# Image tower: window attention, selective scan and routed expert layers

A Trainium2 kernel in raw Bass, and a series of changes to it. Each change is traced through the code, then its result is given.

The kernel walks 16 chunks of 1024 pixels, each in 32 slots, and in mid-run works on several chunks in different stages: attention, preparation of the scan inputs, the scan, and the experts. The sync engine loads and spreads rows, and the tensor engine does matmuls and transposes into six of the eight PSUM banks. The scalar engine does table functions and bank copies, the vector engine multiplies, scans and reduces, and gpsimd does SBUF arithmetic. In the scan, `xd` (8 slots) is multiplied by the B rows in `b_ps`, scanned into `hs` (4 slots), weighted into `hc` (8 slots) and collected in `y_ps`, with `state` carrying the last column onward. Ordering is by explicit semaphores: a `Signal` counts a fixed number of increments per chunk, and a `Use` pairs a `filled` and a `drained` count for each use of a bank.

## The inputs

The reference program's inputs, by name, type and shape:

~~~text
x: float32 [4, 64, 64, 64]
L0_tok_qkv_w: float32 [192, 64]
L0_tok_qkv_b: float32 [192]
L0_tok_proj_w: float32 [64, 64]
L0_tok_proj_b: float32 [64]
L0_attn_norm_w: float32 [64]
L0_attn_in_proj_w: float32 [256, 64]
L0_attn_conv_w: float32 [128, 1, 4]
L0_attn_conv_b: float32 [128]
L0_attn_A_log: float32 [128, 16]
L0_attn_projB_w: float32 [16, 128]
L0_attn_projC_w: float32 [16, 128]
L0_attn_projDelta_w: float32 [128, 128]
L0_attn_projDelta_b: float32 [128]
L0_attn_D: float32 [128]
L0_attn_out_proj_w: float32 [64, 128]
L0_ffn_router_w1: float32 [64, 32]
L0_ffn_router_b1: float32 [32]
L0_ffn_router_w2: float32 [32, 6]
L0_ffn_router_b2: float32 [6]
L0_ffn_expert_w1: float32 [6, 64, 64]
L0_ffn_expert_b1: float32 [6, 64]
L0_ffn_expert_w2: float32 [6, 64, 64]
L0_ffn_expert_b2: float32 [6, 64]
L0_ffn_expert_w3: float32 [6, 64, 64]
L0_ffn_expert_b3: float32 [6, 64]
~~~

## The kernel

This version passes the check below. Parts that the changes do not touch are left out, as marked.

~~~python
from contextlib import ExitStack
import numpy as np
import concourse.bass as bass
from concourse import mybir
F32 = mybir.dt.float32
F32R = mybir.dt.float32r
BF16 = mybir.dt.bfloat16
ALU = mybir.AluOpType
ACT = mybir.ActivationFunctionType
X_AXIS = mybir.AxisListType.X
B, IMG, C = 4, 64, 64
HEADS, HD, WIN = 8, 8, 8
L = IMG * IMG
CH = 1024
NCH = B * L // CH
PER_IMAGE = L // CH
BAND = 512
NW = IMG // WIN
DI, NS, TAPS = 128, 16, 4
GD = 128 // NS
NU = DI // GD
E, EP, RH = 6, 3, 32
LN_EPS = 1e-5
RMS_EPS = 1.1920929e-07
SCALE = HD ** -0.5
ROOT = C ** -0.5
KEPT = [("ident", 128), ("wq", 128), ("wq2", 128), ("wk", 128), ("wk2", 128), ("wv", 128), ("bias_qk", 4),
# ... lines 28 to 32 left out
ONCE = [("bv_rep", 128), ("wp_row", 64), ("normw", 1), ("conv_in", 128), ("conv_tap", 256), ("z_in", 128),
        ("d_skip", 1), ("a_log", NU), ("rb1", 1), ("rw2", E)]
APART = [("eb3", NW * C)]
PACKED = KEPT + ONCE + APART
SELECT = [("unit_sel", 8 * 128), ("w_sel", EP * 128)]
def columns(plan):
    at, out = 0, {}
    for name, n in plan:
        out[name] = (at, at + n)
        at += n
    return out, at
COL, N_PACKED = columns(PACKED)
SEL, N_SELECT = columns(SELECT)
N_KEPT = sum(n for _, n in KEPT)
N_ONCE = sum(n for _, n in ONCE)
A_USES = [("xT", 0), ("k", 1), ("q", 0), ("k2", 1), ("q2", 0), ("v0", 0), ("v1", 1), ("S0", 0), ("S1", 0)]
# ... lines 49 to 51 left out
B_USES = [(n, int(n == "z1")) for n in ("n0", "n1", "conv0", "conv1", "z0", "z1", "d0", "d1", "c0", "c1")]
PAIRED = (0, 3, 1, 4, 2, 5)
W_USES = [(f"wb_{_j}", 0) for _j in PAIRED]
G_USES = [(f"{_n}_{_e}", 0) for _e in range(EP) for _n in ("h1", "h2")]
F_USES = [(n, 0) for n in ("mo", "fT", "r", "lg", "h1_0", "h2_0", "h1_1", "h2_1", "h1_2", "h2_2", "wT", "outT", "out")]
LAYERS = ("h1_0", "h2_0", "h1_1", "h2_1", "h1_2", "h2_2")
LAYERS_PE = {15 + _i: _n for _i, _n in enumerate(LAYERS)}
LAYERS_ACT = {16 + _i: _n for _i, _n in enumerate(LAYERS)}
SLOTS = 2 * NU
AT = {"S": [9 + 2 * _w for _w in range(NW)], "max": [11 + 2 * _w for _w in range(NW)],
      "T": [12 + 2 * _w for _w in range(NW)], "P": [13 + 2 * _w for _w in range(NW)]}
class Signal:
    def __init__(self, sem, per):
        self.sem, self.per = sem, per
    def at(self, chunk, k):
        return max(chunk * self.per + k, 0)
class Use:
    def __init__(self, bank, filled, drained, index):
        self.bank, self.index = bank, index
        self.fills, self.drains = filled, drained
        self.filled, self.drained = filled.sem, drained.sem
    def opens(self, chunk):
        return self.drains.at(chunk, self.index)
    def full(self, chunk):
        return self.fills.at(chunk, self.index + 1)
    def empty(self, chunk):
        return self.drains.at(chunk, self.index + 1)
def tower(nc, x, packed, select, out):
    with ExitStack() as ctx:
        def sb(name, shape, dt=F32):
            return ctx.enter_context(nc.sbuf_tensor(name, shape, dt))
        def sem(name):
            return ctx.enter_context(nc.semaphore(name))
        def sig(name, per):
            return Signal(sem(name), per)
        psum = [ctx.enter_context(nc.psum_tensor(f"bank{i}", [128, 512], F32)) for i in range(8)]
# ... lines 88 to 94 left out
        A = bank_uses("a", A_USES, 4)
        Bk = bank_uses("b", B_USES, 6)
        W = bank_uses("w", W_USES, 6)
        G = bank_uses("g", G_USES, 6)
        F = bank_uses("f", F_USES, 7)
        delta_dram = nc.dram_tensor("delta_rows", (NCH * DI, CH), F32).ap()
        xdel_dram = nc.dram_tensor("xdel_rows", (NCH * DI, CH), F32).ap()
# ... lines 102 to 132 left out
        xnT = sb("xnT", [128, 3 + CH])
        xz = sb("xz", [128, 2, 4, BAND])
        delta, ex_d, ln_d, xdel = (sb(n, [128, CH]) for n in ("delta", "ex_d", "ln_d", "xdel"))
        c_rep = sb("c_rep", [128, CH])
        dl = sb("dl", [128, 4, BAND])
        xd = sb("xd", [128, 8, BAND])
        hs = sb("hs", [128, 4, BAND])
        hc = sb("hc", [128, 8, BAND])
        state = sb("state", [128, NU])
        y_gated = sb("y_gated", [128, NW, 2, 64])
        h1 = sb("h1", [128, NW, C])
        fcen = sb("fcen", [128, NW, C])
        fsq = sb("fsq", [128, NW, C])
# ... lines 146 to 161 left out
        def col(name, a=0, b=None):
            lo, hi = COL[name]
            lo2, hi2 = lo + a, hi if b is None else lo + b
            if lo >= N_KEPT:
                return once[:, lo2 - N_KEPT:hi2 - N_KEPT]
            return wts[:, lo2:hi2]
        def rows(name, n, a=0, b=None):
            return col(name, a, b)[0:n]
# ... lines 170 to 185 left out
        soft_pool = sig("soft_pool", 8)
        kept = sig("kept", 32)
        dl_in = [sig(f"dl_in{i}", SLOTS // 4 * 16) for i in range(4)]
        xd_in = [sig(f"xd_in{i}", SLOTS // 8 * 16) for i in range(8)]
        b_full = sig("b_full", 2)
        decayed = sig("decayed", SLOTS)
        injected = sig("injected", SLOTS)
        scanned = sig("scanned", SLOTS)
        weighted = sig("weighted", SLOTS)
        stated = sig("stated", SLOTS // 2)
        y_quads = sig("y_quads", 8)
        gated = sig("gated", 2)
        skipped = sig("skipped", 2)
# ... lines 199 to 204 left out
        stored = sig("stored", 16 * 16)
        def past(k):
            return k >= 0
        def group(n):
            u = n % NU
            return 4 * (u % 4) + u // 4
        def has(k):
            return 0 <= k < NCH
        def ahead(c, n, k):
            at = (c, n + k) if n + k < SLOTS else (c + 1, n + k - SLOTS)
            return at if has(at[0]) else None
        def attention_at(c, n):
            return (c + 3, n - 8) if n >= 8 else (c + 2, n + 24)
        def run(eng, body):
            for c in range(-3, NCH + 2):
                body(c, c % 2)
        block = ctx.enter_context(nc.Block())
        @block.sync
        def _(sp):
            def load(k):
                if past(k - 1):
                    sp.wait_ge(A["xT"].filled, A["xT"].full(k - 1))
                src = x[bass.ts(k, 2 * WIN), :, :].rearrange("(t i) j h -> (i j) t h", i=2)
                for half in range(2):
# ... lines 229 to 232 left out
            def spread_delta(k, n):
                if n >= 4 or past(k - 1):
                    sp.wait_ge(decayed.sem, decayed.at(k, n - 3))
                sp.dma_start(dl[:, n % 4, :], rows_of(delta_dram, k, group(n), n // NU)).then_inc(dl_in[n % 4].sem, 16)
            def spread_xdel(k, n):
                if n == 0:
                    sp.wait_ge(kept.sem, kept.at(k, 32))
                elif n >= 8 or past(k - 1):
                    sp.wait_ge(scanned.sem, scanned.at(k, n - 7))
                sp.dma_start(xd[:, n % 8, :], rows_of(xdel_dram, k, group(n), n // NU)).then_inc(xd_in[n % 8].sem, 16)
            def heads(k, first, last):
                if first == 0:
# ... lines 245 to 303 left out
            for half in range(2):
                p = slice(RH * half, RH * half + RH)
                sp.dma_start(rb1_2[p, :], packed[0:RH, bias:bias + 1], allow_slow_non_contiguous=True).then_inc(placed, 16)
            sp.wait_ge(setup_dve, 2)
            for half in range(2):
# ... lines 309 to 317 left out
                lo, hi = COL["eb2"]
                sp.dma_start(eb2_x[p, :], packed[other, lo:hi], allow_slow_non_contiguous=True).then_inc(placed, 16)
                lo, hi = COL["rw2"]
            run(sp, body)
            sp.wait_ge(stored.sem, stored.at(NCH - 1, 256))
        @block.tensor
        def _(pe):
            ident = col("ident")
            def turn(to, src, unit, waits):
                if waits:
                    return pe.matmul(to, src, unit, start=True, stop=True)
                return pe.transpose(to, src, unit)
            def spread_b(k, q, h):
                if h == 0:
                    pe.wait_ge(silu_ready.sem, silu_ready.at(k, 1))
                if h or past(k - 1):
                    pe.wait_ge(injected.sem, injected.at(k, NU * h))
                pe.matmul(b_ps[:, :], col("wb"), xz[:, q, h, :], start=True, stop=True).then_inc(b_full.sem, 1)
            def collect(k, q, quad):
                h, i = quad // 4, quad % 4
                if i == 0:
                    pe.wait_ge(skipped.sem, skipped.at(k, h + 1))
                for g in range(4):
                    n = 4 * quad + g
                    pe.wait_ge(weighted.sem, weighted.at(k, n + 1))
                    last = pe.matmul(y_ps[32 * g:32 * g + 32, :], col("y_sel", 32 * i, 32 * i + 32), hc[:, n % 8, :],
                                     start=False, stop=True, skip_group_check=True)
                last.then_inc(y_quads.sem, 1)
            def fill(use, k):
                if use.index or past(k - 1):
                    pe.wait_ge(use.drained, use.opens(k))
            def keys_queries(k, names, weights):
                uses = [A[name] for name in names]
                for use in uses:
                    fill(use, k)
                if names[0] == "k":
                    pe.wait_ge(A["xT"].drained, A["xT"].empty(k))
                for crossed, use in enumerate(uses):
                    for half in range(2):
                        p, to = slice(64 * half, 64 * half + 64), 64 * (half ^ crossed)
                        last = pe.matmul(use.bank[to:to + 64, :], col(weights[crossed], 64 * half, 64 * half + 64)[p], xT[p, :],
                                         start=True, stop=True)
                    last.then_inc(use.filled, 1)
# ... lines 361 to 364 left out
                    keys_queries(k, ("k2", "q2"), ("wk2", "wq2"))
                if s in AT["T"]:
                    turned(k, AT["T"].index(s))
                if s in AT["P"]:
                    values(k, AT["P"].index(s))
            def attend(k, s):
                if s == 0:
                    use = A["xT"]
                    fill(use, k)
                    pe.wait_ge(x_in.sem, x_in.at(k, 32))
                    for i in range(4):
                        last = turn(use.bank[:, 128 * i:128 * i + 128], xin[:, 2 * i:2 * i + 2, :], ident, i == 0)
                    last.then_inc(use.filled, 1)
                for v in range(2):
                    if s == 5 + v:
                        use = A[f"v{v}"]
                        fill(use, k)
                        for i in range(4):
                            w = 4 * v + i
                            for half in range(2):
                                last = pe.matmul(use.bank[64 * half:64 * half + 64, 64 * i:64 * i + 64],
                                                 xT[:, 64 * w:64 * w + 64], col("wv", 64 * half, 64 * half + 64),
                                                 start=True, stop=True)
                        last.then_inc(use.filled, 1)
                if s in AT["S"]:
                    scores(k, AT["S"].index(s))
                if s == 30:
                    use = A["oT"]
                    fill(use, k)
                    pe.wait_ge(att_ready.sem, att_ready.at(k, 1))
                    for i in range(4):
                        last = pe.transpose(use.bank[:, 128 * i:128 * i + 128], att[:, 2 * i:2 * i + 2, :], ident)
                    last.then_inc(use.filled, 1)
                if s == 31:
                    use = A["proj"]
                    fill(use, k)
                    pe.wait_ge(A["oT"].drained, A["oT"].empty(k))
                    for i in range(4):
                        last = pe.matmul(use.bank[:, 128 * i:128 * i + 128], attT[:, 128 * i:128 * i + 128], col("wp"),
                                         start=True, stop=True)
                    last.then_inc(use.filled, 1)
            def scores(k, w):
                use = A[f"S{w}"]
                fill(use, k)
                if w == 0:
                    pe.wait_ge(heads_in.sem, heads_in.at(k, 160))
                    pe.wait_ge(heads_act.sem, heads_act.at(k, HEADS // 2))
                pe.matmul(use.bank[:, :], q_diag[:, w, :], k_heads[:, w, :, :], start=True, stop=True)\
                  .then_inc(use.filled, 1)
# ... lines 414 to 423 left out
            def values(k, w):
                if w == 0:
                    pe.wait_ge(A["v1"].drained, A["v1"].empty(k))
                    pe.wait_ge(A["v0"].drained, A["v0"].empty(k))
                pe.wait_ge(A[f"T{w}"].drained, A[f"T{w}"].empty(k))
                use = A[f"P{w}"]
                fill(use, k)
                for hp in range(4):
                    for par in range(2):
                        last = pe.matmul(use.bank[64 * par:64 * par + 64, 18 * hp:18 * hp + 18],
                                         probsT[:, w % 2, 128 * hp + 64 * par:128 * hp + 64 * par + 64],
                                         v_diag[:, w, 4 * par + hp, :], start=True, stop=True)
                last.then_inc(use.filled, 1)
            def prepare(k, q, n):
# ... lines 438 to 445 left out
                for h in range(2):
# ... lines 447 to 454 left out
                    if n == 6:
                        use = Bk[f"z{h}"]
                        p = slice(64 * h, 64 * h + 64)
                        fill(use, k)
                        if h == 1 and past(k - 2):
                            pe.wait_ge(F["mo"].drained, F["mo"].empty(k - 2))
                        pe.matmul(use.bank[:, :], z_w[p, :], xnT[p, 2 + h + at:2 + h + at + BAND], start=True, stop=True)\
                          .then_inc(use.filled, 1)
                    if n == 10 + h:
                        pe.wait_ge(silu_ready.sem, silu_ready.at(k, 1))
                        from_x(k, q, f"d{h}", "wdelta", h)
                if n == 22:
                    if past(k - 2):
                        pe.wait_ge(G["h2_2"].drained, G["h2_2"].empty(k - 2))
                    from_x(k, q, "c0", "wc", 0)
            def from_x(k, q, name, wt, h):
                use = Bk[name]
                fill(use, k)
                pe.matmul(use.bank[:, :], col(wt), xz[:, q, h, :], start=True, stop=True).then_inc(use.filled, 1)
            def second(k, q, n):
                if n == 0:
                    if past(k - 2):
                        pe.wait_ge(W["wb_5"].drained, W["wb_5"].empty(k - 2))
                    from_x(k, q, "c1", "wc", 1)
            def experts(k, n):
                if n == 4:
                    use = F["mo"]
                    fill(use, k)
                    pe.wait_ge(gated.sem, gated.at(k, 2))
                    for w in range(NW):
                        last = pe.matmul(use.bank[:, C * w:C * w + C], y_gated[:, w, :, :], col("w_out"),
                                         start=True, stop=True)
                    last.then_inc(use.filled, 1)
                if n == 12:
                    use = F["fT"]
                    fill(use, k)
                    if has(k + 2):
                        pe.wait_ge(Bk["z1"].drained, Bk["z1"].empty(k + 2))
                    pe.wait_ge(ln2_pool.sem, ln2_pool.at(k, 7))
                    for i in range(4):
                        last = pe.transpose(use.bank[:, 128 * i:128 * i + 128], fn[:, 2 * i:2 * i + 2, :], ident)
                    last.then_inc(use.filled, 1)
                if n == 13:
                    use = F["r"]
                    fill(use, k)
                    pe.matmul(use.bank[0:2 * RH, :], col("rw1"), fT[:, :], start=True, stop=True).then_inc(use.filled, 1)
                if n == 14:
                    use = F["lg"]
                    fill(use, k)
                    for i in range(4):
                        last = pe.matmul(use.bank[:, 2 * E * i:2 * E * i + 2 * E], rh[:, 128 * i:128 * i + 128],
                                         rw2_2[:, :], start=True, stop=True)
                    last.then_inc(use.filled, 1)
                if n == 23:
                    use = F["wT"]
                    fill(use, k)
                    pe.wait_ge(route_pool.sem, route_pool.at(k, 13))
                    for i in range(4):
                        last = pe.transpose(use.bank[0:4 * E, 128 * i:128 * i + 128],
                                            w_parts[:, 2 * i:2 * i + 2, :, :].bitcast(F32), ident)
                    last.then_inc(use.filled, 1)
                if n == 26:
                    use = F["outT"]
                    fill(use, k)
                    for s in range(2):
                        pe.matmul(use.bank[64 * s:64 * s + 64, :], eb3_2[:, s, :], wT[:, :].bitcast(F32),
                                  start=True, stop=True)
                for e, slot in enumerate((27, 29, 31)):
                    if n == slot:
                        layer3(k, e)
                if n == SLOTS + 2:
                    use = F["out"]
                    fill(use, k)
                    for i in range(4):
                        last = pe.transpose(use.bank[:, 128 * i:128 * i + 128], outT[:, 128 * i:128 * i + 128], ident)
                    last.then_inc(use.filled, 1)
            def weights(k, n, before, chunk):
                if 24 <= n < 24 + 2 * EP:
# ... lines 533 to 535 left out
                    if n == 24:
                        pe.wait_ge(before.drained, before.empty(chunk))
                        pe.wait_ge(F["wT"].drained, F["wT"].empty(k))
                    pe.matmul(use.bank[:, :], w_sel[:, j, :], wT[:, :], start=True, stop=True)\
                      .then_inc(use.filled, 1)
# ... lines 541 to 548 left out
            def layer1(k, e, before):
# ... lines 550 to 552 left out
                if e == 0 and before:
                    pe.wait_ge(before[0].drained, before[0].empty(before[1]))
                for s, use in enumerate(uses):
                    p, at = slice(64 * s, 64 * s + 64), 128 * (EP * s + e)
# ... lines 557 to 568 left out
            def layer3(k, e):
                use = F["outT"]
                pe.wait_ge(W[f"wb_{e + EP}"].drained, W[f"wb_{e + EP}"].empty(k))
                for s in range(2):
                    w3 = ew3_x[:, C * e:C * e + C] if s else col("ew3", C * e, C * e + C)
                    last = pe.matmul(use.bank[64 * s:64 * s + 64, :], w3, ew[:, EP * s + e, :],
                                     start=False, stop=True, skip_group_check=True)
                if e == EP - 1:
                    last.then_inc(use.filled, 1)
# ... lines 578 to 616 left out
        def _(act):
            def tables(name):
                act.preload_act_table_set(name)
            def copy(out_, in_):
                return act.activation(out_, in_, ACT.Copy)
# ... lines 622 to 641 left out
            def attend(k, s):
                if s == 0:
                    use = A["xT"]
                    act.wait_ge(use.filled, use.full(k))
                    copy(xT[:, :].rearrange("p (w i j) -> p w i j", w=NW, i=WIN),
                         use.bank[:, :].rearrange("p (i w j) -> p w i j", w=NW, i=WIN)).then_inc(use.drained, 1)
                for v in range(2):
                    if s == 5 + v:
                        use = A[f"v{v}"]
                        act.wait_ge(use.filled, use.full(k))
                        for half in range(2):
                            p = slice(64 * half, 64 * half + 64)
                            last = copy(v_diag[p, 4 * v:4 * v + 4, :, 9 * half:9 * half + 8],
                                        use.bank[p, 0:256].rearrange("p (w g c) -> p w g c", w=4, g=8))
                        last.then_inc(use.drained, 1)
                if s == 30:
                    use = A["oT"]
                    act.wait_ge(use.filled, use.full(k))
                    copy(attT[:, :], use.bank[:, :]).then_inc(use.drained, 1)
# ... lines 661 to 676 left out
            def prepare(k, q, n):
# ... lines 678 to 696 left out
                for h in range(2):
# ... lines 698 to 704 left out
                    if n == 6 + h:
                        use = Bk[f"z{h}"]
                        act.wait_ge(use.filled, use.full(k))
                        copy(xz[:, q, 2 + h, :], use.bank[:, :]).then_inc(use.drained, 1)
                if n == 8:
                    tables("silu_and_others")
                    act.wait_ge(Bk["z1"].drained, Bk["z1"].empty(k))
                    act.activation(xz[:, q, :, :], xz[:, q, :, :], ACT.Silu).then_inc(silu_ready.sem, 1)
                    tables("natural_log_exp_and_others")
                for h in range(2):
                    if n == 10 + h:
                        use = Bk[f"d{h}"]
                        at = slice(BAND * h, BAND * h + BAND)
                        act.wait_ge(use.filled, use.full(k))
                        if h == 0 and past(k - 1):
                            act.wait_ge(soft_pool.sem, soft_pool.at(k - 1, 8))
# ... lines 721 to 723 left out
                if n == 12:
                    act.wait_ge(Bk["d1"].drained, Bk["d1"].empty(k))
                    act.activation(ex_d[:, :], ex_d[:, :], ACT.Exp, scale=-1.0).then_inc(soft_act.sem, 1)
                    act.wait_ge(soft_act.sem, soft_act.at(k, 1))
                    act.activation(ln_d[:, :], ex_d[:, :], ACT.Ln, bias=1.0).then_inc(soft_act.sem, 1)
                if n == 22:
                    rep(k, "c0", 0)
            def second(k, q, n):
                if n == 1:
                    rep(k, "c1", 1)
                if n in (4, 20):
                    skip(k, q, n // 20)
            def skip(k, q, h):
                if h or past(k - 1):
                    act.wait_ge(gated.sem, gated.at(k, h))
                else:
                    act.wait_ge(opened, 1)
                act.activation(y_ps[:, :], xz[:, q, h, :], ACT.Identity, scale=d_col[:, :]).then_inc(skipped.sem, 1)
            def rep(k, name, h):
                use = Bk[name]
                act.wait_ge(use.filled, use.full(k))
                if past(k - 1):
                    act.wait_ge(weighted.sem, weighted.at(k - 1, NU * h + NU))
                copy(c_rep[:, BAND * h:BAND * h + BAND], use.bank[:, :]).then_inc(use.drained, 1)
            def experts(k, n):
                if n == 7:
                    act.wait_ge(ln2_pool.sem, ln2_pool.at(k, 2))
                    act.activation(fsq[:, :, :], fcen[:, :, :], ACT.Square, scale=ROOT).then_inc(ln2_act.sem, 1)
                if n == 9:
                    act.wait_ge(ln2_dve.sem, ln2_dve.at(k, 2))
                    inv_root(k, st_f, 2, 0, 3, 4, ln2_act, 2)
                if n == 12:
                    use = F["fT"]
                    act.wait_ge(use.filled, use.full(k))
                    copy(fT[:, :], use.bank[:, :]).then_inc(use.drained, 1)
                if n == 13:
                    use = F["r"]
                    act.wait_ge(use.filled, use.full(k))
                    act.activation(rh[:, :], use.bank[0:2 * RH, :], ACT.Relu, bias=rb1_2[:, :]).then_inc(use.drained, 1)
                if n == 16:
                    act.wait_ge(route_pool.sem, route_pool.at(k, 1))
                    act.activation(rt[:, 2, :, :], rt[:, 1, :, :], ACT.Exp).then_inc(route_act.sem, 1)
                if n == 21:
                    act.wait_ge(route_pool.sem, route_pool.at(k, 6))
                    act.activation(st_f[:, 14, :], st_f[:, 13, :], ACT.Exp).then_inc(route_act.sem, 1)
                if n == 23:
                    use = F["wT"]
                    act.wait_ge(use.filled, use.full(k))
                    copy(wT[:, :], use.bank[0:4 * E, :]).then_inc(use.drained, 1)
                if n == SLOTS + 1:
                    use = F["outT"]
                    act.wait_ge(use.filled, use.full(k))
                    copy(outT[:, :], use.bank[:, :]).then_inc(use.drained, 1)
# ... lines 777 to 833 left out
            act.wait_ge(setup_pool, 15)
            act.wait_ge(setup_dve, 11)
            run(act, body)
        @block.vector
        def _(dve):
            def feed(k, n):
                h = n // NU
                dve.wait_ge(xd_in[n % 8].sem, xd_in[n % 8].at(k, 16 * (n // 8) + 16))
                if n % NU == 0:
                    dve.wait_ge(b_full.sem, b_full.at(k, h + 1))
                dve.tensor_tensor(xd[:, n % 8, :], xd[:, n % 8, :], b_ps[:, :], ALU.mult).then_inc(injected.sem, 1)
            def scan(k, n):
                u = n % NU
                dve.wait_ge(injected.sem, injected.at(k, n + 1))
                dve.wait_ge(decayed.sem, decayed.at(k, n + 1))
                if n > 3 or past(k - 1):
                    dve.wait_ge(weighted.sem, weighted.at(k, n - 3))
                    dve.wait_ge(stated.sem, stated.at(k, n // 2 - 1))
                dve.tensor_tensor_scan(hs[:, n % 4, :], decay_ps[n % 2][:, :], xd[:, n % 8, :],
                                       state[:, u:u + 1], ALU.mult, ALU.add).then_inc(scanned.sem, 1)
            def gated_out(k, q, h):
                order = "p (i w j) -> p w i j"
                dve.wait_ge(y_quads.sem, y_quads.at(k, 4 * h + 4))
                if h == 0 and past(k - 1):
                    dve.wait_ge(F["mo"].filled, F["mo"].full(k - 1))
                dve.tensor_tensor(y_gated[:, :, h, :].rearrange("p w (i j) -> p w i j", i=8),
                                  y_ps[:, :].rearrange(order, i=8, w=8),
                                  xz[:, q, 2 + h, :].rearrange(order, i=8, w=8), ALU.mult)\
                   .then_inc(gated.sem, 1)
            def maxima(k, s):
                if s in AT["max"]:
                    w = AT["max"].index(s)
                    use = A[f"S{w}"]
                    dve.wait_ge(use.filled, use.full(k))
                    dve.tensor_reduce(neg_max[:, w % 2, :], use.bank[:, :].rearrange("p (h j) -> p h j", h=HEADS),
                                      X_AXIS, ALU.max, negate=True).then_inc(use.drained, 1)
            def attend(k, s):
                for at, i, name, tab, b in ((2, 1, "k", "cos", 2), (2, 0, "q", "cos", 0), (3, 3, "k2", "sin", 3), (3, 2, "q2", "sin", 1)):
                    if s == at:
                        use = A[name]
                        dve.wait_ge(use.filled, use.full(k))
                        if name == "k" and past(k - 1):
                            dve.wait_ge(heads_in.sem, heads_in.at(k - 1, 160))
                            dve.wait_ge(heads_act.sem, heads_act.at(k - 1, HEADS // 2))
                        dve.scalar_tensor_tensor(
                            out=rot[:, i, :].rearrange("p (w i) -> p w i", w=NW),
                            in0=use.bank[:, :].rearrange("p (w i) -> p w i", w=NW), scalar=col("bias_qk", b, b + 1),
                            in1=col(tab).unsqueeze(1).to_broadcast([128, NW, 64]),
                            op0=ALU.add, op1=ALU.mult).then_inc(use.drained, 1)
                if s == 29:
                    dve.wait_ge(A["P7"].drained, A["P7"].empty(k))
                    if past(k - 1):
                        dve.wait_ge(att_ready.sem, att_ready.at(k - 1, 1))
                    dve.reciprocal(rec[:, :, :].unsqueeze(3), pv[:, :, :, HD:HD + 1]).then_inc(rec_ready.sem, 1)
            def normalize(k, n):
# ... lines 889 to 897 left out
                if n == 9:
                    dve.wait_ge(A["proj"].drained, A["proj"].empty(k))
                    dve.tensor_reduce(st[:, 0, :], hid[:, :, :], X_AXIS, ALU.add).then_inc(done.sem, 1)
                if n == 13:
                    dve.wait_ge(ln1_act.sem, ln1_act.at(k, 1))
                    dve.tensor_reduce(st[:, 2, :], sq[:, :, :], X_AXIS, ALU.add).then_inc(done.sem, 1)
            def prepare(k, n):
                if n == 13:
# ... lines 906 to 909 left out
            def experts(k, q, n):
                st, done = st_f, ln2_dve
                if n == 5:
                    use = F["mo"]
                    dve.wait_ge(use.filled, use.full(k))
                    dve.wait_ge(ln1_pool.sem, ln1_pool.at(k, 15))
                    dve.tensor_tensor(h1[:, :, :], use.bank[:, :].rearrange("p (w h) -> p w h", w=NW), h_ln[:, q, :, :], ALU.add)\
                       .then_inc(use.drained, 1)
                    dve.wait_ge(F["mo"].drained, F["mo"].empty(k))
                    dve.tensor_reduce(st[:, 0, :], h1[:, :, :], X_AXIS, ALU.add).then_inc(done.sem, 1)
                if n == 8:
                    dve.wait_ge(ln2_act.sem, ln2_act.at(k, 1))
                    dve.tensor_reduce(st[:, 2, :], fsq[:, :, :], X_AXIS, ALU.add).then_inc(done.sem, 1)
                if 15 <= n < 23:
                    route(k, n)
                if 25 <= n < 25 + 2 * EP:
                    j = PAIRED[n - 25]
                    use = W[f"wb_{j}"]
                    dve.wait_ge(use.filled, use.full(k))
                    dve.tensor_tensor(ew[:, j, :], ew[:, j, :], use.bank[:, :], ALU.mult).then_inc(use.drained, 1)
                if n == SLOTS + 3:
                    use = F["out"]
                    dve.wait_ge(use.filled, use.full(k))
                    if past(k - 1):
                        dve.wait_ge(stored.sem, stored.at(k - 1, 256))
                    dve.tensor_tensor(res[:, :, :], use.bank[:, :].rearrange("p (w h) -> p w h", w=NW), h1[:, :, :],
                                      ALU.add).then_inc(use.drained, 1)
            def route(k, n):
                st, done = st_f, route_dve
                def over(src, to, op):
                    dve.tensor_reduce(st[:, to, :], rt[:, src, :, :], X_AXIS, op).then_inc(done.sem, 1)
                if n == 15:
                    use = F["lg"]
                    dve.wait_ge(use.filled, use.full(k))
                    dve.tensor_tensor(rt[:, 0, :, :], use.bank[:, 0:NW * E].rearrange("p (w e) -> p w e", w=NW),
                                      col("rb2").unsqueeze(1).to_broadcast([128, NW, E]), ALU.add).then_inc(use.drained, 1)
                    dve.wait_ge(F["lg"].drained, F["lg"].empty(k))
                    over(0, 10, ALU.max)
                if n == 17:
                    dve.wait_ge(route_act.sem, route_act.at(k, 1))
                    over(2, 11, ALU.add)
                    dve.wait_ge(done.sem, done.at(k, 2))
                    dve.reciprocal(st[:, 12, :], st[:, 11, :]).then_inc(done.sem, 1)
                for i, (at, src, to, mask, count) in enumerate(((18, 3, 16, 4, 2), (19, 5, 10, 6, 3), (20, 7, 17, 8, 5),
                                                                (21, 9, 10, 10, 7))):
                    if n == at:
                        dve.wait_ge(route_pool.sem, route_pool.at(k, count))
                        over(src, to, ALU.max)
                        dve.wait_ge(done.sem, done.at(k, 4 + 2 * i))
                        dve.tensor_tensor(rt[:, mask, :, :], rt[:, src, :, :],
                                          st[:, to, :].unsqueeze(2).to_broadcast([128, NW, E]), ALU.is_equal)\
                           .then_inc(done.sem, 1)
                if n == 22:
                    dve.wait_ge(route_pool.sem, route_pool.at(k, 8))
                    dve.reciprocal(st[:, 18, :], st[:, 15, :]).then_inc(done.sem, 1)
            def body(c, odd):
                for n in range(SLOTS):
                    k, s = attention_at(c, n)
# ... lines 968 to 1006 left out
            dve.wait_ge(setup_pe, 1)
            dve.tensor_copy(h_bias[:, :], b_ps[:, 0:C]).then_inc(setup_dve, 1)
            dve.wait_ge(setup_dve, 11)
            dve.wait_ge(setup_pool, 15)
            run(dve, body)
        @block.gpsimd
        def _(pool):
            def const(i):
                return eps[:, i:i + 1].to_broadcast([128, NW])
            def center(k, src, st, dst, done):
                pool.tensor_tensor(st[:, 1, :], st[:, 0, :], const(4), ALU.mult).then_inc(done.sem, 1)
                pool.wait_ge(done.sem, done.at(k, 1))
                pool.tensor_tensor(dst[:, :, :], src[:, :, :], st[:, 1, :].unsqueeze(2).to_broadcast([128, NW, C]),
                                   ALU.subtract).then_inc(done.sem, 1)
            def refine(k, st, w, r0, tmp, dst, done, first):
                pool.tensor_tensor(st[:, tmp, :], st[:, r0, :], st[:, r0, :], ALU.mult).then_inc(done.sem, 1)
                pool.wait_ge(done.sem, done.at(k, first + 1))
                pool.tensor_tensor(st[:, tmp + 1, :], st[:, tmp, :], st[:, w, :], ALU.mult).then_inc(done.sem, 1)
                pool.wait_ge(done.sem, done.at(k, first + 2))
                pool.tensor_tensor(st[:, tmp, :], st[:, tmp + 1, :], const(5), ALU.add).then_inc(done.sem, 1)
                pool.wait_ge(done.sem, done.at(k, first + 3))
                pool.tensor_tensor(st[:, dst, :], st[:, tmp, :], st[:, r0, :], ALU.mult).then_inc(done.sem, 1)
                pool.wait_ge(done.sem, done.at(k, first + 4))
            def scale(k, src, r, dst, done):
                pool.tensor_tensor(dst[:, :, :], src[:, :, :], r.unsqueeze(2).to_broadcast([128, NW, C]),
                                   ALU.mult).then_inc(done.sem, 1)
            def weigh(k, n):
                h = n // NU
                pool.wait_ge(scanned.sem, scanned.at(k, n + 1))
                if n % NU == 0:
                    pool.wait_ge(Bk[f"c{h}"].drained, Bk[f"c{h}"].empty(k))
                if n >= 8 or past(k - 1):
                    pool.wait_ge(y_quads.sem, y_quads.at(k, n // 4 - 1))
                pool.tensor_tensor(hc[:, n % 8, :], hs[:, n % 4, :], c_rep[:, BAND * h:BAND * h + BAND], ALU.mult)\
                    .then_inc(weighted.sem, 1)
                if n % 2:
                    u, last = n % NU, hs[:, n % 4 - 1:n % 4 + 1, BAND - 1]
                    if h == 0:
                        pool.tensor_copy(state[:, u - 1:u + 1], last).then_inc(stated.sem, 1)
                    else:
                        pool.tensor_tensor(state[:, u - 1:u + 1], last,
                                           col("keep", k + 1, k + 2).to_broadcast([128, 2]), ALU.mult)\
                            .then_inc(stated.sem, 1)
            def attend(k, s):
                for at, i, names in ((4, 1, ("k", "k2")), (4, 0, ("q", "q2"))):
                    if s == at:
                        for name in names:
                            pool.wait_ge(A[name].drained, A[name].empty(k))
                        pool.tensor_tensor(rot[:, i, :], rot[:, i, :], rot[:, 2 + i, :], ALU.add).then_inc(roped.sem, 1)
                if s == 29:
                    pool.wait_ge(rec_ready.sem, rec_ready.at(k, 1))
                    pool.tensor_tensor(att[:, :, :].rearrange("p w (h c) -> p w h c", h=HEADS), pv[:, :, :, 0:HD],
                                       rec[:, :, :].unsqueeze(3).to_broadcast([128, NW, HEADS, HD]), ALU.mult)\
                        .then_inc(att_ready.sem, 1)
            def normalize(k, n):
# ... lines 1062 to 1064 left out
                if n == 23:
                    pool.wait_ge(ln1_act.sem, ln1_act.at(k, 4))
                    refine(k, st_a, 3, 5, 7, 6, ln1_pool, 2)
                    pool.tensor_tensor(st_a[:, 9, :], st_a[:, 2, :], st_a[:, 6, :], ALU.mult).then_inc(ln1_pool.sem, 1)
                    pool.wait_ge(ln1_pool.sem, ln1_pool.at(k, 7))
                    pool.tensor_tensor(st_a[:, 14, :], st_a[:, 9, :], st_a[:, 6, :], ALU.mult).then_inc(ln1_pool.sem, 1)
                    scale(k, cen, st_a[:, 6, :], lnx, ln1_pool)
                if n == 25:
# ... lines 1073 to 1075 left out
            def prepare(k, q, n):
                if n == 6:
                    if past(k - 2):
                        pool.wait_ge(F["mo"].drained, F["mo"].empty(k - 2))
                    pool.tensor_tensor(h_ln[:, q, :, :], hid[:, :, :], lnx[:, :, :], ALU.add).then_inc(ln1_pool.sem, 1)
                if 13 <= n < 21:
# ... lines 1082 to 1096 left out
            def experts(k, n):
                if n == 6:
                    pool.wait_ge(ln2_dve.sem, ln2_dve.at(k, 1))
                    center(k, h1, st_f, fcen, ln2_pool)
                if n == 11:
                    pool.wait_ge(ln2_act.sem, ln2_act.at(k, 4))
                    refine(k, st_f, 3, 5, 7, 6, ln2_pool, 2)
                    scale(k, fcen, st_f[:, 6, :], fn, ln2_pool)
                route(k, n)
# ... lines 1106 to 1108 left out
                def wide_of(slot):
                    return st[:, slot, :].unsqueeze(2).to_broadcast(wide)
                def step(to, a, b, op):
                    pool.tensor_tensor(to, a, b, op).then_inc(done.sem, 1)
                def after(k_done):
                    pool.wait_ge(done.sem, done.at(k, k_done))
                def row(i):
                    return rt[:, i, :, :]
# ... lines 1117 to 1149 left out
                    step(w_parts[:, :, 1, :], row(13), w_parts[:, :, 0, :].bitcast(F32), ALU.subtract)
            def body(c, odd):
                for n in range(SLOTS):
                    k, s = attention_at(c, n)
                    if has(c):
                        weigh(c, n)
                    if has(c - 1):
                        experts(c - 1, n)
                    if has(k):
                        attend(k, s)
                    if has(c + 2):
                        normalize(c + 2, n)
                    if has(c + 1):
# ... lines 1163 to 1171 left out
            pool.wait_ge(setup_pool, 6)
            pool.memset(state[:, :], 0.0).then_inc(setup_pool, 1)
            for i, v in enumerate((LN_EPS, RMS_EPS, -0.5 * LN_EPS, -0.5 * RMS_EPS, 1.0 / C, 1.5, -2.0, 1.0)):
                pool.memset(eps[:, i:i + 1], v).then_inc(setup_pool, 1)
# ... lines 1176 to 1178 left out
def pack(v):
    w = np.zeros((128, N_PACKED), np.float32)
    s = np.zeros((128, N_SELECT), np.float32)
    def put(name, a, row=0, at=0):
        lo = COL[name][0] + at
        w[row:row + a.shape[0], lo:lo + a.shape[1]] = a
# ... lines 1185 to 1201 left out
    for ch in range(128):
        c = ch % HD
        ang = pos * freq[(c % 4) // 2]
        ang = np.repeat(ang, WIN) if c < 4 else np.tile(ang, WIN)
# ... lines 1206 to 1258 left out
def kernel(**inputs):
# ... lines 1260 to 1265 left out
    args = [nc.dram_tensor(f"in_{n}_dram", a.shape, F32, kind="ExternalInput").ap() for n, a in arrays.items()]
    out = nc.dram_tensor("out_dram", (B * IMG, IMG, C), F32, kind="ExternalOutput").ap()
# ... lines 1268 to 1271 left out
~~~

## The check

Each version is built for the chip and then run in the instruction-level simulator with its race detector on. The run must end, and the outputs must be finite and agree with the reference within bounds. A version can fail by a data race (a PSUM bank conflict among them), a semaphore race, a deadlock, NaN or inf, wrong values, a read of memory that it has not written, or a refusal by the build. The simulator fills memory that was never written with NaN and refuses most reads of bytes that still belong to an earlier tile.

## Change 1, to the kernel above

~~~diff
--- before.py
+++ after.py
@@ -60,6 +60,7 @@
 SLOTS = 2 * NU
 AT = {"S": [9 + 2 * _w for _w in range(NW)], "max": [11 + 2 * _w for _w in range(NW)],
       "T": [12 + 2 * _w for _w in range(NW)], "P": [13 + 2 * _w for _w in range(NW)]}
+POOL_UNITS = (26, 28, 29, 30, 31)
 class Signal:
     def __init__(self, sem, per):
         self.sem, self.per = sem, per
@@ -136,6 +137,7 @@
         c_rep = sb("c_rep", [128, CH])
         dl = sb("dl", [128, 4, BAND])
         xd = sb("xd", [128, 8, BAND])
+        b_sb = sb("b_sb", [128, BAND])
         hs = sb("hs", [128, 4, BAND])
         hc = sb("hc", [128, 8, BAND])
         state = sb("state", [128, NU])
@@ -189,7 +191,9 @@
         xd_in = [sig(f"xd_in{i}", SLOTS // 8 * 16) for i in range(8)]
         b_full = sig("b_full", 2)
         decayed = sig("decayed", SLOTS)
-        injected = sig("injected", SLOTS)
+        injected = sig("injected", SLOTS - len(POOL_UNITS))
+        pool_injected = sig("pool_injected", len(POOL_UNITS))
+        b_copied = sig("b_copied", 1)
         scanned = sig("scanned", SLOTS)
         weighted = sig("weighted", SLOTS)
         stated = sig("stated", SLOTS // 2)
@@ -210,6 +214,8 @@
             return 4 * (u % 4) + u // 4
         def has(k):
             return 0 <= k < NCH
+        def by_dve(n):
+            return n - sum(u < n for u in POOL_UNITS)
         def ahead(c, n, k):
             at = (c, n + k) if n + k < SLOTS else (c + 1, n + k - SLOTS)
             return at if has(at[0]) else None
@@ -331,7 +337,7 @@
                 if h == 0:
                     pe.wait_ge(silu_ready.sem, silu_ready.at(k, 1))
                 if h or past(k - 1):
-                    pe.wait_ge(injected.sem, injected.at(k, NU * h))
+                    pe.wait_ge(injected.sem, injected.at(k, by_dve(NU * h)))
                 pe.matmul(b_ps[:, :], col("wb"), xz[:, q, h, :], start=True, stop=True).then_inc(b_full.sem, 1)
             def collect(k, q, quad):
                 h, i = quad // 4, quad % 4
@@ -837,14 +843,23 @@
         @block.vector
         def _(dve):
             def feed(k, n):
+                if n in POOL_UNITS:
+                    return
                 h = n // NU
                 dve.wait_ge(xd_in[n % 8].sem, xd_in[n % 8].at(k, 16 * (n // 8) + 16))
                 if n % NU == 0:
                     dve.wait_ge(b_full.sem, b_full.at(k, h + 1))
                 dve.tensor_tensor(xd[:, n % 8, :], xd[:, n % 8, :], b_ps[:, :], ALU.mult).then_inc(injected.sem, 1)
+                if n == NU:
+                    if past(k - 1):
+                        dve.wait_ge(pool_injected.sem, pool_injected.at(k - 1, len(POOL_UNITS)))
+                    dve.tensor_copy(b_sb[:, :], b_ps[:, :]).then_inc(b_copied.sem, 1)
             def scan(k, n):
                 u = n % NU
-                dve.wait_ge(injected.sem, injected.at(k, n + 1))
+                if n in POOL_UNITS:
+                    dve.wait_ge(pool_injected.sem, pool_injected.at(k, POOL_UNITS.index(n) + 1))
+                else:
+                    dve.wait_ge(injected.sem, injected.at(k, by_dve(n + 1)))
                 dve.wait_ge(decayed.sem, decayed.at(k, n + 1))
                 if n > 3 or past(k - 1):
                     dve.wait_ge(weighted.sem, weighted.at(k, n - 3))
@@ -1047,6 +1062,11 @@
                         pool.tensor_tensor(state[:, u - 1:u + 1], last,
                                            col("keep", k + 1, k + 2).to_broadcast([128, 2]), ALU.mult)\
                             .then_inc(stated.sem, 1)
+            def feed(k, n):
+                if n == POOL_UNITS[0]:
+                    pool.wait_ge(b_copied.sem, b_copied.at(k, 1))
+                pool.wait_ge(xd_in[n % 8].sem, xd_in[n % 8].at(k, 16 * (n // 8) + 16))
+                pool.tensor_tensor(xd[:, n % 8, :], xd[:, n % 8, :], b_sb[:, :], ALU.mult).then_inc(pool_injected.sem, 1)
             def attend(k, s):
                 for at, i, names in ((4, 1, ("k", "k2")), (4, 0, ("q", "q2"))):
                     if s == at:
@@ -1153,6 +1173,8 @@
                     k, s = attention_at(c, n)
                     if has(c):
                         weigh(c, n)
+                        if n + 2 in POOL_UNITS:
+                            feed(c, n + 2)
                     if has(c - 1):
                         experts(c - 1, n)
                     if has(k):
~~~

The change moves the `xd` multiply for the five units in `POOL_UNITS` from the vector engine to gpsimd, which reads `b_sb`, a copy of `b_ps`. Two things are to be checked: whether the `injected` wait in `spread_b` keeps `b_ps` intact until the copy into `b_sb` has read it, and whether gpsimd reaches each `feed` without waiting on a `scan` that needs its `pool_injected`.

`spread_b` waits for `injected.at(k, by_dve(NU * h))`, with 27 counts per chunk. No unit of `POOL_UNITS` lies below 16, so `by_dve(16)` is 16 and the second half's matmul waits for units 0 to 15. At `h == 0` the wait is 27k, every vector multiply of the chunks before. The copy follows unit 16's multiply and precedes those of units 17 to 25 and 27. The Trainium skill's TensorE page calls the vector queue strict FIFO, so the copy reads `b_ps` ahead of these ten, whose counts lie inside 27k. `b_ps` stays intact.

On gpsimd, `feed(c, n + 2)` follows `weigh(c, n)`, which waits for the scan of unit n. Units 26, 28, 29, 30 and 31 are fed at slots 24, 26, 27, 28 and 29, after the scans of exactly those slots. Scan 26 needs the feed of slot 24; scans 28 and 29 need the feeds of slots 26 and 27. The load of unit n waits for `scanned.at(k, n - 7)`, the scan of unit n - 8. Among the scans, each feed needs only older ones. Unit 26's feed also waits for `b_copied`, raised by the copy after unit 16's multiply. That copy's wait for the five `pool_injected` counts of the chunk before, which protects `b_sb`, is met by then, since unit 16's load waits for the scan of unit 8. No circle closes.

Verdict: it passes the check.

Result: the version passed the check.

## Change 2, to the kernel above

~~~diff
--- before.py
+++ after.py
@@ -368,6 +368,10 @@
                 if s in AT["P"]:
                     values(k, AT["P"].index(s))
             def attend(k, s):
+                if s == 1:
+                    keys_queries(k, ("k", "q"), ("wk", "wq"))
+                if s == 3:
+                    keys_queries(k, ("k2", "q2"), ("wk2", "wq2"))
                 if s == 0:
                     use = A["xT"]
                     fill(use, k)
@@ -388,21 +392,21 @@
                         last.then_inc(use.filled, 1)
                 if s in AT["S"]:
                     scores(k, AT["S"].index(s))
-                if s == 30:
+                if s == 31:
                     use = A["oT"]
                     fill(use, k)
                     pe.wait_ge(att_ready.sem, att_ready.at(k, 1))
                     for i in range(4):
                         last = pe.transpose(use.bank[:, 128 * i:128 * i + 128], att[:, 2 * i:2 * i + 2, :], ident)
                     last.then_inc(use.filled, 1)
-                if s == 31:
-                    use = A["proj"]
-                    fill(use, k)
-                    pe.wait_ge(A["oT"].drained, A["oT"].empty(k))
-                    for i in range(4):
-                        last = pe.matmul(use.bank[:, 128 * i:128 * i + 128], attT[:, 128 * i:128 * i + 128], col("wp"),
-                                         start=True, stop=True)
-                    last.then_inc(use.filled, 1)
+            def project(k):
+                use = A["proj"]
+                fill(use, k)
+                pe.wait_ge(A["oT"].drained, A["oT"].empty(k))
+                for i in range(4):
+                    last = pe.matmul(use.bank[:, 128 * i:128 * i + 128], attT[:, 128 * i:128 * i + 128], col("wp"),
+                                     start=True, stop=True)
+                last.then_inc(use.filled, 1)
             def scores(k, w):
                 use = A[f"S{w}"]
                 fill(use, k)
@@ -460,7 +464,7 @@
                             pe.wait_ge(F["mo"].drained, F["mo"].empty(k - 2))
                         pe.matmul(use.bank[:, :], z_w[p, :], xnT[p, 2 + h + at:2 + h + at + BAND], start=True, stop=True)\
                           .then_inc(use.filled, 1)
-                    if n == 10 + h:
+                    if n == 9 + h:
                         pe.wait_ge(silu_ready.sem, silu_ready.at(k, 1))
                         from_x(k, q, f"d{h}", "wdelta", h)
                 if n == 22:
@@ -519,7 +523,7 @@
                     for s in range(2):
                         pe.matmul(use.bank[64 * s:64 * s + 64, :], eb3_2[:, s, :], wT[:, :].bitcast(F32),
                                   start=True, stop=True)
-                for e, slot in enumerate((27, 29, 31)):
+                for e, slot in enumerate((28, 30, 32)):
                     if n == slot:
                         layer3(k, e)
                 if n == SLOTS + 2:
~~~

The change adds `keys_queries` calls to the tensor engine's `attend`, turns the projection into a function `project`, and shifts the slots of the `oT`, `d0`/`d1` and `layer3` work. Two things are to be checked: whether `keys_queries` runs once per pair and chunk, as the `A` counts assume, and whether `project` is called once per chunk so that `A["proj"].filled` reaches its awaited value.

`keys_queries(k, ("k2", "q2"), ("wk2", "wq2"))` is still printed above `attend`, and the diff deletes no call. The kernel it starts from also fills `k`, since the vector `attend` waits for `A["k"].filled`. With the added calls each pair runs twice per chunk. `A["k"]` is the first `A_USES` entry on bank 1, index 0, so in chunk 0 `fill` gives it no wait. `fill` on `A["q"]` and the `A["xT"].empty(0)` wait both ask for the single drain of `xT`, already met at the first call.

So the second call writes the bank of `k` with no wait for its drain, while the first call's `filled` count has released the vector engine's `scalar_tensor_tensor` at `s == 2` to read it. The Trainium skill's PSUM page makes a tensor write against a vector read in one bank and quadrant a collision.

`project` is only defined: the diff removes the `s == 31` branch and adds no call, so the projection is never computed. That second fault lies behind the whole attention, after the bank of `k`.

Verdict: it fails with a data race.

Result: the version failed with a data race.

~~~text
PsumBankConflict: PSUM bank conflict (core 0): DVE READ(bank5) and the earlier PE WRITE(bank5) both use PSUM bank 5, partitions 0-31, and nothing orders them: the earlier instruction is PE instruction #11 and engine DVE is only synchronized with PE instructions through #8. Two engines may not access one 2048-byte PSUM bank within the same 32-partition quadrant at the same time, reads included and whether or not their bytes overlap (here partitions 0-63 on PE and 0-127 on DVE): the bank is one single-ported RAM per partition and the hardware does not arbitrate. On trn2 the NEFF runs to completion and NRT reports TRAINIUM_NC_ERROR_TYPE_PSUM_COLLISION (NRT_EXEC_COMPLETED_WITH_ERR, code 1004), a colliding read can return corrupted data and a colliding Activation or DVE write is mostly dropped; measured for every pairing of a PE write, an Activation read or write and a DVE read or write in one block, clean across quadrants and across banks. Order the two with a semaphore wait, or put them on different banks. (neuron-cc's scheduler fences such pairs, in a pass concourse does not run; Tile serializes the accesses to each PSUM bank.)
[cut]
~~~

## Change 3, on top of change 1

~~~diff
--- before.py
+++ after.py
@@ -60,7 +60,7 @@
 SLOTS = 2 * NU
 AT = {"S": [9 + 2 * _w for _w in range(NW)], "max": [11 + 2 * _w for _w in range(NW)],
       "T": [12 + 2 * _w for _w in range(NW)], "P": [13 + 2 * _w for _w in range(NW)]}
-POOL_UNITS = (26, 28, 29, 30, 31)
+POOL_UNITS = (24, 26, 28, 30)
 class Signal:
     def __init__(self, sem, per):
         self.sem, self.per = sem, per
@@ -338,6 +338,8 @@
                     pe.wait_ge(silu_ready.sem, silu_ready.at(k, 1))
                 if h or past(k - 1):
                     pe.wait_ge(injected.sem, injected.at(k, by_dve(NU * h)))
+                if h == 0 and past(k - 1):
+                    pe.wait_ge(b_copied.sem, b_copied.at(k - 1, 1))
                 pe.matmul(b_ps[:, :], col("wb"), xz[:, q, h, :], start=True, stop=True).then_inc(b_full.sem, 1)
             def collect(k, q, quad):
                 h, i = quad // 4, quad % 4
@@ -739,6 +741,11 @@
                     rep(k, "c1", 1)
                 if n in (4, 20):
                     skip(k, q, n // 20)
+                if n == 17:
+                    act.wait_ge(b_full.sem, b_full.at(k, 2))
+                    if past(k - 1):
+                        act.wait_ge(pool_injected.sem, pool_injected.at(k - 1, len(POOL_UNITS)))
+                    copy(b_sb[:, :], b_ps[:, :]).then_inc(b_copied.sem, 1)
             def skip(k, q, h):
                 if h or past(k - 1):
                     act.wait_ge(gated.sem, gated.at(k, h))
@@ -850,10 +857,6 @@
                 if n % NU == 0:
                     dve.wait_ge(b_full.sem, b_full.at(k, h + 1))
                 dve.tensor_tensor(xd[:, n % 8, :], xd[:, n % 8, :], b_ps[:, :], ALU.mult).then_inc(injected.sem, 1)
-                if n == NU:
-                    if past(k - 1):
-                        dve.wait_ge(pool_injected.sem, pool_injected.at(k - 1, len(POOL_UNITS)))
-                    dve.tensor_copy(b_sb[:, :], b_ps[:, :]).then_inc(b_copied.sem, 1)
             def scan(k, n):
                 u = n % NU
                 if n in POOL_UNITS:
~~~

The change moves the copy of `b_ps` into `b_sb` from the vector engine to slot 17 of the scalar engine and makes `POOL_UNITS` four even units. Two things are to be checked: whether the `b_copied` wait in `spread_b` orders the copy before `b_ps` is rewritten, and whether the scalar engine's waits on `b_full` and `pool_injected` can always be met without a cycle.

`b_copied` has one count per chunk, now raised by the scalar engine's `copy(b_sb[:, :], b_ps[:, :])`. At `h == 0` `spread_b` waits for `b_copied.at(k - 1, 1)`, so chunk k - 1's copy has read the bank before it is rewritten. The `h == 1` matmul precedes chunk k's copy through `b_full.at(k, 2)`. This place holds.

`b_full.at(k, 2)` needs units 0 to 15 injected, `by_dve(16)` being 16. `pool_injected.at(k - 1, 4)` needs gpsimd's feeds at slots 22, 24, 26 and 28 of chunk k - 1, which wait for that chunk's copy, an earlier scalar instruction. These waits form no cycle.

The second count of `b_full` also opens the vector multiplies of units 16 to 23, 25, 27, 29 and 31, each reading all of `b_ps`. Neither scalar wait counts a multiply of this half. A multiply past unit 16 has no wait of its own but its `xd_in` load, so for those that run near slot 17 nothing printed orders them against the copy. By the Trainium skill's PSUM page, a scalar read and a vector read of one bank and quadrant at once collide and mostly return wrong data.

Verdict: it fails with a data race.

Result: the version failed with a data race.

~~~text
PsumBankConflict: PSUM bank conflict (core 0): Activation READ(bank2) and the earlier DVE READ(bank2) both use PSUM bank 2, partitions 0-31, and nothing orders them: the earlier instruction is DVE instruction #103 and engine Activation is only synchronized with DVE instructions through #102. Two engines may not access one 2048-byte PSUM bank within the same 32-partition quadrant at the same time, reads included and whether or not their bytes overlap (here partitions 0-127 on DVE and 0-127 on Activation): the bank is one single-ported RAM per partition and the hardware does not arbitrate. On trn2 the NEFF runs to completion and NRT reports TRAINIUM_NC_ERROR_TYPE_PSUM_COLLISION (NRT_EXEC_COMPLETED_WITH_ERR, code 1004), a colliding read can return corrupted data and a colliding Activation or DVE write is mostly dropped; measured for every pairing of a PE write, an Activation read or write and a DVE read or write in one block, clean across quadrants and across banks. Order the two with a semaphore wait, or put them on different banks. (neuron-cc's scheduler fences such pairs, in a pass concourse does not run; Tile serializes the accesses to each PSUM bank.)
[cut]
~~~
